# Graph network: edge-masked attention, then two layers of relational graph convolution

A Trainium2 kernel in Tile, and a series of changes to it. Each change is traced through the code, then its result is given.

Edge lists are turned into cell addresses on the vector engine, and gpsimd scatters mask values and edge counts into DRAM tables while PE runs the attention projections. The scores and softmax follow head pair by head pair, then the output projection; near the end of the head pairs the count tables are loaded into `A`, one 384 by 384 block for each of six relations. `add_up` and `share` divide each block by its column counts, and `mix` combines the six into the four bases of `At`, which the two convolution layers multiply with the node features. `manual_schedule` keeps PE, gpsimd, the sync queue and the vector engine in the order of the code. Each pool tag has a fixed number of slots, a PSUM bank tag has one, and a new tile waits until every access to the tile that holds its slot is done.

## The inputs

The reference program's inputs, by name, type and shape:

~~~text
x: float32 [384, 1024]
src: int32 [12672]
dst: int32 [12672]
edge_type_5: int32 [12672]
edge_type_6: int32 [12672]
L0_gnn_edge_type_weights: float32 [4]
L0_gnn_wq: float32 [1024, 1024]
L0_gnn_bq: float32 [1024]
L0_gnn_wk: float32 [1024, 1024]
L0_gnn_bk: float32 [1024]
L0_gnn_wv: float32 [1024, 1024]
L0_gnn_bv: float32 [1024]
L0_gnn_wiq: float32 [1024, 1024]
L0_gnn_biq: float32 [1024]
L0_gnn_wik: float32 [1024, 1024]
L0_gnn_bik: float32 [1024]
L0_gnn_wiv: float32 [1024, 1024]
L0_gnn_biv: float32 [1024]
L0_gnn_wo: float32 [1024, 1024]
L0_gnn_bo: float32 [1024]
L1_gnn_w_in: float32 [1024, 768]
L1_gnn_b_in: float32 [768]
L1_gnn_basis: float32 [2, 4, 768, 768]
L1_gnn_comp: float32 [2, 6, 4]
L1_gnn_root: float32 [2, 768, 768]
L1_gnn_conv_bias: float32 [2, 768]
L1_gnn_bn_gamma: float32 [2, 768]
L1_gnn_bn_beta: float32 [2, 768]
L1_gnn_w_out: float32 [768, 1024]
L1_gnn_b_out: float32 [1024]
L1_gnn_ln_gamma: float32 [1024]
L1_gnn_ln_beta: float32 [1024]
~~~

## The kernel

This version passes the check below. Parts that the changes do not touch are left out, as marked.

~~~python
import math
from contextlib import ExitStack
import numpy as np
import concourse.bass as bass
import concourse.tile as tile
from concourse import mybir
from concourse._compat import with_exitstack
F32 = mybir.dt.float32
F16 = mybir.dt.float16
BF16 = mybir.dt.bfloat16
I32 = mybir.dt.int32
AF = mybir.ActivationFunctionType
ALU = mybir.AluOpType
P = 128
N = 384
NT = N // P
E = 12672
EC = E // P
D = 1024
KD = D // P
H = 16
HD = D // H
DC = 768
KC = DC // P
HC = DC // 2
HN = N // 2
R = 6
B = 4
L = 2
LN_EPS = 1e-5
BN_EPS = 1e-5
NEG = -1e30
MT = 4
PER = 27
PAD = MT * PER
DEALT = 7
PIECES = (0, 1, 3, 6, 9, 12, 15, 18, 21, 24, PER)
MCELLS, ACELLS = N * N, N * R * N
BQ, BK, BV, BIQ, BIK, BIV, B_IN, CB, GAM, BET, NCOL = 0, 8, 16, 24, 32, 40, 48, 54, 66, 78, 90
R_BO, R_BOUT, R_LNG, R_LNB = range(4)
@with_exitstack
def gnn_kernel(ctx: ExitStack, tc: tile.TileContext, out, x, edges, chunks, cols, rows, small,
               wq, wk, wv, wiq, wik, wiv, wo, w_in, basis, root, w_out):
    nc = tc.nc
    PSUM = bass.MemoryType.PSUM
    ctx.enter_context(tc.manual_schedule(engines={mybir.EngineType.PE, mybir.EngineType.Pool, mybir.EngineType.SP,
                                                  mybir.EngineType.DVE}))
    const = ctx.enter_context(tc.tile_pool(name="const", bufs=1))
    wpool = ctx.enter_context(tc.tile_pool(name="wpool", bufs=5))
    keep = ctx.enter_context(tc.tile_pool(name="keep", bufs=1))
    tiny = ctx.enter_context(tc.tile_pool(name="tiny", bufs=4))
    tables = ctx.enter_context(tc.tile_pool(name="tables", bufs=1, space=bass.MemoryType.DRAM))
    psum = ctx.enter_context(tc.tile_pool(name="psum", bufs=1, space=PSUM))
    ring = list(range(8))
    def bank(i, name):
        return psum.tile([P, 512], F32, tag=f"bank{i}", name=name)
    def next_bank(name, among=range(8)):
        i = next(i for i in ring if i in among)
        ring.remove(i)
        ring.append(i)
        return bank(i, name)
    def wload(src, name):
        w = wpool.tile([P, *src.shape[1:]], F32, tag="w", name=name)
        nc.sync.dma_start(w, src)
        return w
    turn = [0]
    def evacuate(dst, src, bias=None, relu=False):
        turn[0] ^= 1
        if turn[0]:
            if relu:
                nc.scalar.activation(dst, src, AF.Relu, bias=0.0 if bias is None else bias)
            elif bias is not None:
                nc.scalar.activation(dst, src, AF.Identity, bias=bias)
            else:
                nc.scalar.copy(dst, src)
        elif relu:
            if bias is None:
                nc.vector.tensor_scalar(dst, src, 0.0, None, ALU.max)
            else:
                nc.vector.tensor_scalar(dst, src, bias, 0.0, ALU.add, ALU.max)
        elif bias is not None:
            nc.vector.tensor_scalar(dst, src, bias, None, ALU.add)
        else:
            nc.vector.tensor_copy(dst, src)
    x_sb = keep.tile([P, NT, D], F32, name="x_sb")
    for t in range(NT):
        nc.sync.dma_start(x_sb[:, t, :], x[t * P:(t + 1) * P, :])
    nat = const.tile([EC, 3, P], I32, name="nat")
    nc.sync.dma_start(nat, chunks)
    cell_n = const.tile([EC, P], F32, name="cell_n")
    keys_n = const.tile([EC, P], I32, name="keys_n")
    cols_sb = const.tile([P, NCOL], F32, name="cols_sb")
    nc.scalar.dma_start(cols_sb, cols)
    small_sb = const.tile([P, 52], F32, name="small_sb")
    jp = const.tile([P, P], I32, name="jp")
    nc.gpsimd.iota(jp, pattern=[[1, P]], base=0, channel_multiplier=-1)
    ident = const.tile([P, P], F32, name="ident")
    nc.vector.tensor_scalar(ident, jp, 0.0, None, ALU.is_equal)
    ones = const.tile([P, P], F32, name="ones")
    nc.gpsimd.memset(ones, 1.0)
    hT = keep.tile([P, KD, N], F32, tag="hT", name="hT")
# ... lines 102 to 104 left out
    mask8 = keep.tile([P, NT, N], F32, tag="mask8", name="mask8")
    def row_sums(src, n=2):
        st = tiny.tile([P, 4, 6], F32, tag="st", name="st")[:, :n, :]
        for j in range(n):
            nc.vector.bn_stats(st[:, j, :], src(j))
        return st
    def row_spread(st):
        mv = tiny.tile([P, 2], F32, tag="mv", name="mv")
        nc.vector.bn_aggr(mv, st.rearrange("p a b -> p (a b)"))
        sd = tiny.tile([P, 1], F32, tag="sd", name="sd")
        nc.vector.tensor_scalar(sd, mv[:, 1:2], LN_EPS, None, ALU.add)
        nc.scalar.activation(sd, sd, AF.Sqrt)
        return mv, sd
    def spread_of_x(t):
        return row_spread(row_sums(lambda j: x_sb[:, t, j * 512:(j + 1) * 512]))
    def norm(t, h, mv, sd, parts=1):
        nc.vector.reciprocal(sd, sd)
        for cs in np.split(np.arange(D), parts):
            cs = slice(cs[0], cs[-1] + 1)
            nc.vector.tensor_scalar(h[:, cs], x_sb[:, t, cs], mv[:, 0:1], sd, ALU.subtract, ALU.mult)
    def relu_T(dst, t, h, turns=(None, None)):
        for k in range(0, KD, 4):
            ps = next_bank("ps_h")
            for j in range(4):
                nc.tensor.transpose(ps[:, j * P:(j + 1) * P], h[:, (k + j) * P:(k + j + 1) * P], ident)
            if turns[k // 4] is not None:
                turn[0] = turns[k // 4]
            evacuate(dst[:, k:k + 4, t * P:(t + 1) * P], ps.rearrange("p (k n) -> p k n", k=4), relu=True)
    mtab = [tables.tile([MCELLS + P, 1], F32, name=f"mtab{i}") for i in range(MT)]
    atab = [tables.tile([ACELLS + P, 1], F32, name=f"atab{i}") for i in range(2)]
    keys_d = tables.tile([PAD, P], I32, name="keys_d")
    def edge_steps(ep, none, zero):
        edges_i = ep.tile([P, 4, EC], I32, name="edges_i")
        nc.sync.dma_start(edges_i, edges)
        nc.sync.dma_start(small_sb, small.to_broadcast([P, 52]))
        def clear_mask(i):
            nc.sync.dma_start(mtab[i][:MCELLS, :].rearrange("(p f) o -> p (f o)", p=P), none)
        clear_mask(0)
        clear_mask(1)
        yield
        own = ep.tile([P, 2, PAD], F32, name="own")
        sr = ep.tile([P, EC], F32, name="sr")
        key = ep.tile([P, EC], F32, name="key")
        nc.vector.scalar_tensor_tensor(own[:, 0, :EC], edges_i[:, 0, :], float(N), edges_i[:, 1, :], ALU.mult, ALU.add)
        nc.vector.scalar_tensor_tensor(key, own[:, 0, :EC], 8.0, edges_i[:, 3, :], ALU.mult, ALU.add)
        nc.vector.scalar_tensor_tensor(sr, edges_i[:, 0, :], float(R), edges_i[:, 3, :], ALU.mult, ALU.add)
        nc.vector.scalar_tensor_tensor(own[:, 1, :EC], sr, float(N), edges_i[:, 1, :], ALU.mult, ALU.add)
        part = ep.tile([P, 1], F32, name="part")
        nc.vector.tensor_scalar(part, jp[:, 0:1], -1.0, None, ALU.mult)
        away = ep.tile([P, 2, PAD], F32, name="away")
        for i, n in ((0, MCELLS), (1, ACELLS)):
            nc.vector.tensor_scalar(away[:, i, :EC], own[:, i, :EC], part, -1.0, ALU.subtract, ALU.mult)
            nc.vector.tensor_scalar(away[:, i, :EC], away[:, i, :EC], float(n), None, ALU.add)
        later = ep.tile([P, P], F32, name="later")
        nc.vector.tensor_scalar(later, jp, 0.0, None, ALU.is_gt)
        weigh = ep.tile([P, P], F32, name="weigh")
        nc.vector.tensor_scalar(weigh, later, 1023.0, 1.0, ALU.mult, ALU.add)
        sp = ep.tile([P, 3, 4], F32, name="sp")
# ... lines 163 to 168 left out
        code = ep.tile([P, EC], I32, name="code")
        nc.vector.tensor_scalar(code, edges_i[:, 2, :], 3.0, None, ALU.add)
        nc.vector.tensor_scalar(code, code, 3, None, ALU.bitwise_and)
        pick = ep.tile([P, EC], F32, name="pick")
        m_val = const.tile([P, EC], F32, name="m_val")
# ... lines 174 to 177 left out
        count = const.tile([P, 2, PAD], F32, name="count")
        at = const.tile([P, 2, PAD], I32, name="at")
        def tables_in(r):
            return MT if r < EC - (MT - 1) * PER else MT - 1
        def find_cells(p):
            r0, r1 = PIECES[p:p + 2]
            nt = tables_in(r0)
            keys, cells = [ep.tile([P, MT * 3, P], I32, tag=tag, name=tag, bufs=bufs)[:, :nt * (r1 - r0)]
                           for tag, bufs in (("keys", 3), ("cells", 1))]
            nc.sync.dma_start(keys.rearrange("p (j c) n -> p j (c n)", j=nt),
                              keys_d.rearrange("(j c) n -> j (c n)", j=MT)[None, :nt, r0 * P:r1 * P]
                              .to_broadcast([P, nt, (r1 - r0) * P]))
            nc.vector.tensor_scalar(cells, keys, 3, None, ALU.logical_shift_right)
            def rounds(v):
                return v.rearrange("p (j c) -> p j c", j=MT)[:, :nt, r0:r1]
            def find(i, row, mine, times, least):
                for n in range(nt * (r1 - r0)):
                    c = n // (r1 - r0) * PER + r0 + n % (r1 - r0)
                    same = ep.tile([P, P], F32, tag="same", name="same", bufs=2)
                    nc.vector.scalar_tensor_tensor(same, row[:, n, :], mine[:, c:c + 1], times,
                                                   ALU.is_equal, ALU.mult, accum_out=count[:, i, c:c + 1])
                off = ep.tile([P, MT, 3], F32, tag="off", name="off", bufs=2)[:, :nt, :r1 - r0]
                nc.vector.scalar_tensor_tensor(off, rounds(count[:, i, :]), least, rounds(away[:, i, :]),
                                               ALU.is_ge, ALU.mult)
                nc.vector.tensor_tensor(rounds(at[:, i, :]), off, rounds(own[:, i, :]), ALU.add)
            find(0, cells, own[:, 0, :], later, 1.0)
            return lambda: find(1, keys, key, weigh, 1024.0)
        def put_mask(c):
            nc.gpsimd.indirect_dma_start(mtab[c // PER][:, :], bass.IndirectOffsetOnAxis(at[:, 0, c:c + 1], 0),
                                         m_val[:, c:c + 1], None)
        def put_count():
            i, c = next(counts)
            nc.gpsimd.indirect_dma_start(atab[0 if i < 18 - DEALT else i % 2][:, :],
                                         bass.IndirectOffsetOnAxis(at[:, 1, c:c + 1], 0),
                                         count[:, 1, c:c + 1], None, compute_op=ALU.add)
        def clear(i, r):
            nc.sync.dma_start(atab[i][:ACELLS, :].rearrange("(r p f) o -> r p (f o)", p=P, r=R)[r], zero)
        counts = enumerate(j * PER + r for r in range(PER) for j in range(tables_in(r)))
        def put_rounds(p):
            for r in range(*PIECES[p:p + 2]):
                for j in range(tables_in(r)):
                    put_mask(j * PER + r)
                if r >= DEALT:
                    put_count()
        rest = [find_cells(0)]
# ... lines 223 to 228 left out
            find_more()
        rest = []
        for step in range(2, 18):
            yield
            if rest:
                rest.pop()()
            for i in {5: (0,), 6: (1,), 7: (2, 3), 8: (4, 5)}.get(step, (step - 4,) if 10 <= step < 16 else ()):
                clear(i // R, i % R)
            if step in (3, 6, 8, 10, 12, 14, 16):
                rest.append(find_cells(max(3, step // 2 + 1)))
            for p in {8: (3,), 9: (4,), 10: (5,), 11: (6,), 16: (7, 8), 17: (9,)}.get(step, ()):
                put_rounds(p)
        yield
        for i in range(EC - PER + DEALT):
            put_count()
            if i == 1:
                V = [mask8] + [ep.tile([P, NT, N], F32, tag=f"V{j}", name=f"V{j}") for j in range(1, MT)]
                for v, tab in zip(V, mtab):
                    nc.gpsimd.dma_start(v, tab[:MCELLS, :].rearrange("(t p d) o -> p t (d o)", p=P, t=NT))
                for v in V[1:]:
                    given = ep.tile([P, NT, N], F32, tag="given", name="given")
                    nc.vector.tensor_scalar(given, v, 4.0 * NEG, None, ALU.is_gt)
                    nc.vector.copy_predicated(mask8, given.bitcast(I32), v)
                for n in range(NT):
                    blk = mask8[:, n, n * P:(n + 1) * P]
                    bare = ep.tile([P, P], F32, tag="bare", name="bare", bufs=2)
                    nc.vector.scalar_tensor_tensor(bare, blk, 4.0 * NEG, ident, ALU.is_lt, ALU.mult)
                    nc.vector.copy_predicated(blk, bare.bitcast(I32), sp[:, 2, 3:4].to_broadcast([P, P]))
    A = None
    def mix(l, r, At, bs=range(B)):
        for b in bs:
            w = small_sb[:, 4 + (l * R + r) * B + b:][:, :1]
            if r == 0:
                nc.scalar.activation(At[:, b], A[:, r], AF.Identity, scale=w)
            else:
                nc.vector.scalar_tensor_tensor(At[:, b], A[:, r], w, At[:, b], ALU.mult, ALU.add)
    sums = {}
    def add_up(r):
        sums[r] = late.tile([P, N], F32, tag="sum", name="sum", bufs=4)
        nc.gpsimd.tensor_tensor(sums[r], A[:, r, 0, :], A[:, r, 1, :], ALU.add)
        nc.gpsimd.tensor_tensor(sums[r], sums[r], A[:, r, 2, :], ALU.add)
    def share(r):
        ps = next_bank("ps_cnt", ring[1:])
        nc.tensor.matmul(ps[:, :N], ones, sums[r], start=True, stop=True)
        rn = late.tile([P, N], F32, tag="rn", name="rn", bufs=2)
        nc.vector.tensor_scalar(rn, ps[:, :N], 1.0, None, ALU.max)
        nc.vector.reciprocal(rn, rn)
        nc.vector.tensor_tensor(A[:, r], A[:, r], rn[:, None, :].to_broadcast([P, NT, N]), ALU.mult)
        if r + 4 < R:
            add_up(r + 4)
    with ExitStack() as inner:
        ap = inner.enter_context(tc.tile_pool(name="attn", bufs=2))
        def act_tile(name):
            return ap.tile([P, KD, N], F32, tag="T", name=name, bufs=4)
        def quarter(X, i, j):
            return X[:, i * 4:i * 4 + 4, j * HN:(j + 1) * HN]
        def node_sum(T, i, X, dst):
            a, b = {1: (quarter(X, 0, 1), quarter(X, 0, 0)), 2: (quarter(X, 1, 1), T.get(1)),
                    3: (quarter(X, 1, 1), quarter(X, 0, 1)), 4: (quarter(X, 1, 0), T.get(2))}[i]
            nc.vector.tensor_tensor(dst, a, b, ALU.subtract)
            T[i] = dst
        def output_sums(a, S):
            for i, x, y, op in ((0, a[1][0], a[1][1], ALU.add), (1, S[:, 0], a[0][0], ALU.subtract),
                                (2, a[0][0], a[1][0], ALU.subtract), (3, a[0][1], S[:, 1], ALU.subtract)):
                nc.vector.tensor_tensor(S[:, i], x, y, op)
            return S
        def multiply(ps, a, b, start=False):
            for k in range(4):
                nc.tensor.matmul(ps, a[:, k, :], b[:, k, :], start=start and k == 0, stop=(k == 3),
                                 skip_group_check=not start)
        def open_banks(name):
            pb, pc, pa = [next_bank(name)[:, :HN] for _ in range(3)]
            return pa, pb, pc
        def project(w, src, bias, name, on_part=None, on_start=None):
# ... lines 303 to 323 left out
        def fill(n):
            for _ in range(n):
                if next(steps, "end") == "end":
                    break
        boB = ap.tile([P, D], F32, name="boB", bufs=1)
        with tc.tile_pool(name="edge", bufs=1, side="right") as ep:
            none = ep.tile([P, NT * N], F32, tag="V1", name="none")
            nc.gpsimd.memset(none, 8.0 * NEG)
            zero = ep.tile([P, NT * N], F32, tag="V2", name="zero")
            nc.gpsimd.memset(zero, 0.0)
            xn = ap.tile([P, NT, D], F32, tag="T", name="xn", bufs=4)
            with tc.manual_schedule(engines={mybir.EngineType.Activation}):
                def norm_on_act(t, mv, sd):
                    nc.vector.reciprocal(sd, sd)
                    off = tiny.tile([P, 1], F32, tag="off1", name="off1")
                    nc.vector.scalar_tensor_tensor(off, mv[:, 0:1], -1.0, sd, ALU.mult, ALU.mult)
                    nc.scalar.activation(xn[:, t, :], x_sb[:, t, :], AF.Identity, bias=off, scale=sd)
# ... lines 341 to 353 left out
            def last_chunk():
                with tc.manual_schedule(engines={mybir.EngineType.Activation}):
                    relu_T(hT, 2, xn[:, 2, :], (1, 0))
            T = {}
            def sum_tile(i):
                return ep.tile([P, 4, HN], F32, tag=f"T{i}", name="T")
            plan = [(*i, part) for i in (("q2", wiq, BIQ), ("k", wk, BK), ("k2", wik, BIK), ("v", wv, BV)) for part in range(4)]
            loaded, S = [], []
            def prepare():
                name, w, _, part = plan[len(loaded)]
                wt_ = wload(w[part], f"w_{name}")
                loaded.append([[wt_[:, i * 4:i * 4 + 4, o * P:(o + 1) * P] for i in range(2)] for o in range(2)])
                S.append(output_sums(loaded[-1], ep.tile([P, 4, 4, P], F32, tag="S", name="S", bufs=2)))
            def sums_of_q(part, q):
                if part == 3:
                    prepare()
                for i in {2: (1,), 3: (2, 3, 4)}.get(part, ()):
                    node_sum(T, i, q, sum_tile(i))
# ... lines 372 to 375 left out
            for n, (name, w, bias, part) in enumerate(plan):
# ... lines 377 to 395 left out
                nc.scalar.activation(quads[0][1], pa, AF.Identity, bias=bs[0])
                multiply(pb, a[0][1], quarter(src, 1, 0), True)
                nc.vector.tensor_tensor(quads[0][0], quads[0][0], pb, ALU.add)
                ends = part == 3 and name != "v"
                follow = dst if name == "k" else hT
                if ends:
                    node_sum(T, 1, follow, sum_tile(1))
                multiply(pa, s[:, 2], T[3])
                nc.vector.tensor_tensor(quads[1][1], quads[1][1], pa, ALU.add)
                multiply(pc, s[:, 3], quarter(src, 1, 1))
                nc.vector.tensor_tensor(quads[0][1], quads[0][1], pc, ALU.add)
                if ends:
                    node_sum(T, 2, follow, sum_tile(2))
                    node_sum(T, 3, follow, sum_tile(3))
                def rest(pa=pa, a=a, t=T[4], out=quads[1][0], b=bs[1], follow=follow if ends else None):
                    multiply(pa, a[1][1], t)
                    nc.scalar.activation(out, pa, AF.Identity, bias=b)
                    if follow is not None:
                        node_sum(T, 4, follow, sum_tile(4))
                if name == "v" and part < NT:
                    nc.vector.tensor_tensor(x_sb[:, part, :], x_sb[:, part, :], boB, ALU.add)
            rest()
            q2, k2, v = made["q2"], made["k2"], made["v"]
            v2 = ap.tile([P, NT, D], F32, tag="T", name="v2", bufs=4)
            def second_v(half, t, w):
                ps = next_bank("ps_v2", (4, 5, 6, 7))
                for k in range(KD):
                    nc.tensor.matmul(ps, v[:, k, t * P:(t + 1) * P], w[k // 4][:, k % 4, :],
                                     start=(k == 0), stop=(k == KD - 1))
                return lambda: nc.scalar.copy(v2[:, t, half * 512:(half + 1) * 512], ps)
            for half in range(2):
                w = [wload(wiv[half, j], "w_v2") for j in range(2)]
                for t in range(NT - 2 * half):
                    second_v(half, t, w)()
            fill(1000)
        late = ctx.enter_context(tc.tile_pool(name="late", bufs=1, side="right"))
        soft_stack = ExitStack()
        soft = soft_stack.enter_context(tc.tile_pool(name="soft", bufs=1, side="right"))
        At = late.tile([P, B, NT, N], F32, name="At")
        A = late.tile([P, R, NT, N], F32, tag="A", name="A")
        prA = keep.tile([P, KD, N], F32, tag="hT", name="prA")
        prB = soft.tile([P, KD, N], F32, name="prB")
        w_o = [[wload(wo[half, j], "w_o") for j in range(2)] for half in range(2)]
        attT = act_tile("attT")
        scale = 1.0 / math.sqrt(HD)
        STEPS = (H // 2) * NT
        def pair(g):
            return g // NT, g % NT
        def probs(g):
            i = g % 8
            return (prA if i < 4 else prB)[:, 2 * (i % 4):2 * (i % 4) + 2, :]
        score = {}
        def scores(g):
            hc, t = pair(g)
            score[g] = [bank(g % 2 * 2 + j, "ps_s") for j in range(2)]
            for j in range(2):
                ho = slice(j * HD, (j + 1) * HD)
                nc.tensor.matmul(score[g][j][:, :N], q2[ho, hc, t * P:(t + 1) * P], k2[ho, hc, :],
                                 start=True, stop=True)
        total = {}
        def exponents(g):
            t = g % NT
            total[g] = tiny.tile([P, 2], F32, tag="total", name="total")
            tops = tiny.tile([P, 2], F32, tag="top", name="top")
            s = []
            for j, ps in enumerate(score.pop(g)):
                s.append(soft.tile([P, N], F32, tag="s", name="s", bufs=4))
                nc.vector.tensor_tensor_reduce(s[j], ps[:, :N], mask8[:, t, :], -scale, 3.0e38,
                                               ALU.add, ALU.min, tops[:, j:j + 1])
            for j in range(2):
                nc.scalar.activation(probs(g)[:, j, :], s[j], AF.Exp, bias=tops[:, j:j + 1], scale=-1.0,
                                     accum_out=total[g][:, j:j + 1])
        def normalise(g):
            inv = tiny.tile([P, 2], F32, tag="inv", name="inv")
            nc.vector.reciprocal(inv, total.pop(g))
            for j in range(2):
                nc.vector.tensor_scalar(probs(g)[:, j, :], probs(g)[:, j, :], inv[:, j:j + 1], None, ALU.mult)
        def turned(g):
            return At[:, g % 4, 0:2, :]
        def turn_probs(g):
            p, m = pair(g)
            for j in range(2):
                ps = next_bank("ps_pT", (4, 5, 6))
                for t in range(NT):
                    nc.tensor.transpose(ps[:, t * P:(t + 1) * P], probs(NT * p + t)[:, j, m * P:(m + 1) * P], ident)
                (nc.scalar.copy if j else nc.vector.tensor_copy)(turned(g)[:, j, :], ps[:, :N])
        pso = {}
        def gather(g):
            p, m = pair(g)
            if m == 0:
                pso[p] = bank(7, "ps_o")
            for j in range(2):
                h = 2 * p + j
                nc.tensor.matmul(pso[p][j * HD:(j + 1) * HD, :N], v2[:, m, h * HD:(h + 1) * HD], turned(g)[:, j, :],
                                 start=(m == 0), stop=(m == NT - 1))
            if m == NT - 1:
                nc.scalar.activation(attT[:, p, :], pso.pop(p)[:, :N], AF.Identity, bias=cols_sb[:, BIV + p:BIV + p + 1])
        def multiply_o(ps, t, half, ks):
            for k in ks:
                nc.tensor.matmul(ps, attT[:, k, t * P:(t + 1) * P], w_o[half][k // 4][:, k % 4, :],
                                 start=(k == 0), stop=(k == KD - 1))
        LEAD = 5
        for f in (0, 2):
            scores(f)
            scores(f + 1)
            put_v = second_v(1, f // 2 + 1, w)
            for i in (f, f + 1):
                exponents(i)
                if i:
                    normalise(i - 1)
            put_v()
        scores(4)
        scores(5)
        exponents(4)
        normalise(3)
        for g in range(STEPS + 1):
# ... lines 512 to 520 left out
            if g == STEPS:
                ps_y = [next_bank("ps_y", range(7)) for _ in range(2)]
                multiply_o(ps_y[0], 0, 0, range(KD - 1))
            if g > 0:
                gather(g - 1)
            if f + 2 == STEPS:
                w_x = [act_tile("w_x") for _ in range(2)]
                for half in range(2):
                    nc.sync.dma_start(w_x[half], w_in[half])
                tabs = [tab[:ACELLS, :].rearrange("(t p r d) o -> r p t (d o)", p=P, r=R, t=NT) for tab in atab]
                w_first = [wload(basis[0, 0, part], "w_c") for part in range(3)]
                w_first += [wload(basis[0, 1, part], "w_c") for part in range(2)]
                for r in range(2):
                    nc.sync.dma_start(A[:, r], tabs[0][r])
                for r in range(R):
                    nc.gpsimd.dma_start(A[:, r], tabs[1][r], accum_op=ALU.add)
                    if r + 2 < R:
                        nc.gpsimd.dma_start(A[:, r + 2], tabs[0][r + 2])
                    if 0 < r < 5:
                        add_up(r - 1)
        soft_stack.close()
        xtp = ctx.enter_context(tc.tile_pool(name="xtp", bufs=2, side="right"))
        spare = xtp.tile([P, 3, 4, HN], F32, tag="XT", name="spare")
        XT = xtp.tile([P, KC, N], F32, tag="XT", name="XT")
        T4 = keep.tile([P, 4, HN], F32, tag="mask8", name="T4")
        T = {}
        S = At.rearrange("p b t n -> p (b t n)")
        S = [S[:, i * 2048:(i + 1) * 2048].rearrange("p (i k o) -> p i k o", i=4, k=4) for i in range(2)]
        a = [[[w_x[oc // 3][:, i * 4:i * 4 + 4, oc % 3 * P:(oc % 3 + 1) * P] for i in range(2)]
              for oc in (2 * p, 2 * p + 1)] for p in range(3)]
        h2T = keep.tile([P, KD, N], F32, tag="hT", name="h2T")
        xn = ap.tile([P, NT, D], F32, tag="T", name="xn", bufs=4)
        for t in range(NT):
            last = t == NT - 1
            for half in range(2):
                hs = slice(half * 512, (half + 1) * 512)
                if last and half:
                    for j in range(2):
                        ps = next_bank("ps_y")[:, :256]
                        cs = slice(j * 256, (j + 1) * 256)
                        for k in range(KD):
                            nc.tensor.matmul(ps, attT[:, k, t * P:(t + 1) * P], w_o[1][k // 4][:, k % 4, cs],
                                             start=(k == 0), stop=(k == KD - 1))
                        add_y(512 + j * 256, ps)
# ... lines 565 to 573 left out
                if half == 0:
                    st = tiny.tile([P, 4, 6], F32, tag="st", name="st")
                def add_y(c0, ps):
                    cs = slice(c0, c0 + ps.shape[1])
                    nc.vector.tensor_tensor(x_sb[:, t, cs], ps, x_sb[:, t, cs], ALU.add)
                    for c in range(c0, cs.stop, 256):
                        nc.vector.bn_stats(st[:, c // 256, :], x_sb[:, t, c:c + 256])
# ... lines 581 to 589 left out
        def first_products(p):
            pa, pb, _ = banks[p]
            multiply(pa, a[p][0][0], quarter(h2T, 0, 0), True)
            multiply(pb, a[p][0][1], quarter(h2T, 1, 0), True)
# ... lines 594 to 600 left out
        for p in range(3):
# ... lines 602 to 608 left out
            def add_up_quad(quad, ps):
                nc.vector.tensor_tensor(quad, quad, ps, ALU.add)
                nc.scalar.activation(quad, quad, AF.Relu)
# ... lines 612 to 622 left out
            if p == 0:
                output_sums(a[2], S[0])
            def rest(pa=pa, x=a[p][1][1], quad=quads[1][0], b=bs[1]):
                multiply(pa, x, T[4])
                nc.scalar.activation(quad, pa, AF.Relu, bias=b)
        rest()
    with tc.tile_pool(name="conv", bufs=1) as cp:
        def block(X, n, i):
            return X.rearrange("p (c i) n -> p i c n", i=2)[:, i, :, n * P:(n + 1) * P]
        def node_sums(X):
            S = cp.tile([P, 4, 3, P], F32, tag="S", name="S")
            for i, a, b, op in ((0, block(X, 1, 0), block(X, 1, 1), ALU.add), (1, S[:, 0], block(X, 0, 0), ALU.subtract),
                                (2, block(X, 0, 0), block(X, 1, 0), ALU.subtract),
                                (3, block(X, 0, 1), S[:, 1], ALU.subtract)):
                nc.vector.tensor_tensor(S[:, i], a, b, op)
            return S
        def weight_sums(w):
            T13 = keep.tile([P, 3, 2, HC], F32, tag="hT", name="T13")
            T2 = keep.tile([P, 3, HC], F32, tag="mask8", name="T2")
            for c in range(3):
                nc.vector.tensor_tensor(T13[:, c], w[c][:, :, HC:], w[c][:, 0, :].rearrange("p (o d) -> p o d", o=2),
                                        ALU.subtract)
                nc.vector.tensor_tensor(T2[:, c], w[c][:, 1, HC:], T13[:, c, 0], ALU.subtract)
            return T13[:, :, 0], T2, T13[:, :, 1]
        def last_sums(w, T2):
            T4 = cp.tile([P, 3, HC], F32, tag="T4", name="T4")
            for c in range(3):
                nc.vector.tensor_tensor(T4[:, c], w[c][:, 1, :HC], T2[:, c], ALU.subtract)
            return T4
        w_first = [w_first[:3], w_first[3:]]
        def load_basis(l, b):
            w = w_first.pop(0) if w_first else []
            return w + [wload(basis[l, b, part], "w_c") for part in range(len(w), 3)]
        def shares(*rs):
            return lambda: [share(r) for r in rs]
        def mixes(l, r, *bs):
            return lambda: mix(l, r, At, bs)
        between = {(0, 1, 0): shares(0), (0, 1, 1): shares(1), (0, 1, 2): lambda: mix(0, 0, At),
                   (0, 1, 4): mixes(0, 1, 0, 1), (0, 2, 0): shares(2), (0, 2, 2): shares(3),
                   (0, 2, 4): mixes(0, 2, 0, 1), (0, 3, 0): shares(4), (0, 3, 1): shares(5),
                   (0, 3, 4): lambda: [mix(0, r, At, (0, 1)) for r in (3, 4, 5)],
                   **{(0, 4, r): mixes(0, r, 2, 3) for r in range(1, R)},
                   (1, 0, 0): mixes(1, 0, 0, 1, 2, 3)}
        for i in range(10):
            between[1, (i + 1) // 3, (i + 1) % 3] = mixes(1, 1 + i // 2, *((0, 1), (2, 3))[i % 2])
        def go_between(*site):
            between.pop(site, lambda: None)()
        S = node_sums(XT)
        w = load_basis(0, 0)
        T = weight_sums(w)
        for l in range(L):
            H_ = cp.tile([P, B, NT, DC], F32, tag="H", name="H")
            rest = lambda: None
            for b in range(B):
                hs = [[H_[:, b, n, i * HC:(i + 1) * HC] for i in range(2)] for n in range(NT)]
                pe, pf, pb, pc, pa = [next_bank("ps_g")[:, :N] for _ in range(5)]
                kept = ring[-2:]
                def times(ps, x, y, start=False):
                    for c in range(3):
                        nc.tensor.matmul(ps, x[:, c], y(c), start=start and c == 0, stop=(c == 2),
                                         skip_group_check=not start)
                for c in range(3):
                    for ps, n, i, o, first in ((pa, 0, 0, 0, True), (pe, 2, 0, 0, True), (pf, 2, 0, 1, True),
                                               (pb, 0, 1, 0, True), (pe, 2, 1, 0, False), (pf, 2, 1, 1, False)):
                        nc.tensor.matmul(ps, block(XT, n, i)[:, c], w[c][:, i, o * HC:(o + 1) * HC],
                                         start=(first and c == 0), stop=(c == 2 and (i == 1 or ps is pa)))
# ... lines 689 to 703 left out
                nc.vector.tensor_tensor(hs[1][1], hs[1][1], pa, ALU.add)
                def rest(pa=pa, X=XT, T4=T4, dst=hs[1][0]):
                    times(pa, block(X, 1, 1), lambda c: T4[:, c])
                    nc.scalar.copy(dst, pa)
                if b + 1 < B:
                    w = load_basis(l, b + 1)
                    T = weight_sums(w)
                go_between(l, b, 4)
            w = [wload(root[l, part], "w_c") for part in range(3)]
            XN = xtp.tile([P, KC, N], F32, tag="XT", name="XN")
            pr = [next_bank("ps_c", [i for i in range(8) if i not in kept])[:, :N] for _ in range(KC)]
            for k in range(KC):
                for o in range(KC):
                    nc.tensor.matmul(pr[o], w[k // 2][:, k % 2, o * P:(o + 1) * P], XT[:, k, :], start=(k == 0),
                                     stop=(k == KC - 1))
                if k == 0:
                    rest()
                go_between(l, B, k)
            room2 = keep.tile([P, KD * N], F32, tag="hT", name="room2")
            spaces = [room2[:, 2304:]]
            if l + 1 < L:
                spaces += [v.rearrange("p i k o -> p (i k o)")[:, i * 768:(i + 1) * 768] for v, n in
                           ((cp.tile([P, 4, 3, P], F32, tag="S", name="sums"), 2),
                            (wpool.tile([P, 2, 6, P], F32, tag="w", name="sums"), 2)) for i in range(n)]
                spaces.append(cp.tile([P, 3, HC], F32, tag="T4", name="sums").rearrange("p c d -> p (c d)")[:, :768])
                w = load_basis(l + 1, 0)
            else:
                room = late.tile([P, R * NT * N], F32, tag="A", name="room")
                spaces += [room[:, 3 * D + i * 768:3 * D + (i + 1) * 768] for i in range(5)]
                rowsB = room[:, :3 * D].rearrange("p (j d) -> p j d", j=3)
                for j, r in enumerate((R_BOUT, R_LNG, R_LNB)):
                    nc.scalar.dma_start(rowsB[:, j, :], rows[r:r + 1, :].to_broadcast([P, D]))
            def measure(o):
                nc.vector.tensor_tensor(XN[:, o, :], XN[:, o, :], XT[:, o, :], ALU.add)
                st = tiny.tile([P, 6], F32, tag="stb", name="stb")
                nc.vector.bn_stats(st, XN[:, o, :])
                mv = tiny.tile([P, 2], F32, tag="mvb", name="mvb")
                nc.vector.bn_aggr(mv, st)
                sc = tiny.tile([P, 3], F32, tag="sc", name="sc")
                nc.vector.tensor_scalar(sc[:, 0:1], mv[:, 1:2], BN_EPS, None, ALU.add)
                nc.scalar.activation(sc[:, 0:1], sc[:, 0:1], AF.Sqrt)
                return o, mv, sc
            def normalise_layer(o, mv, sc):
                c = l * KC + o
                nc.vector.reciprocal(sc[:, 0:1], sc[:, 0:1])
                nc.vector.tensor_tensor(sc[:, 1:2], sc[:, 0:1], cols_sb[:, GAM + c:GAM + c + 1], ALU.mult)
                nc.vector.tensor_tensor(sc[:, 2:3], mv[:, 0:1], sc[:, 1:2], ALU.mult)
                nc.vector.tensor_tensor(sc[:, 2:3], cols_sb[:, BET + c:BET + c + 1], sc[:, 2:3], ALU.subtract)
                nc.vector.tensor_scalar(XN[:, o, :], XN[:, o, :], sc[:, 1:2], sc[:, 2:3], ALU.mult, ALU.add)
            def begin(o):
                c = l * KC + o
                nc.scalar.activation(XN[:, o, :], pr[o], AF.Identity, bias=cols_sb[:, CB + c:CB + c + 1])
            def h(o, i):
                return H_.rearrange("p b n d -> p (b n) d")[:, i * 6:i * 6 + 6, o * P:(o + 1) * P]
            def q(i, j):
                return At.rearrange("p b n d -> p (b n) d")[:, i * 6:i * 6 + 6, j * HN:(j + 1) * HN]
            def times(ps, x, y, start=False, stop=True):
                for c in range(6):
                    nc.tensor.matmul(ps, x[:, c], y[:, c], start=start and c == 0, stop=stop and c == 5,
                                     skip_group_check=True)
            T1, T2 = [room2[:, i * 1152:(i + 1) * 1152].rearrange("p (c d) -> p c d", c=6) for i in range(2)]
            T4 = keep.tile([P, 6, HN], F32, tag="mask8", name="T4")
# ... lines 766 to 771 left out
            def feature_sums(p):
                s0, s1, s3 = spaces[p % 2 * 3:][:3]
                o0, o1 = 2 * p, 2 * p + 1
                S.append((s0, s1, h(o1, 0), s3))
                for dst, x, y, op in ((s0, h(o1, 0), h(o1, 1), ALU.add), (s1, s0, h(o0, 0), ALU.subtract),
                                      (h(o1, 0), h(o0, 0), h(o1, 0), ALU.subtract),
                                      (s3, h(o0, 1), s1, ALU.subtract)):
                    nc.vector.tensor_tensor(dst, x, y, op)
                    yield
            S = []
# ... lines 782 to 784 left out
            def take(o, j, ps):
                dst = XN[:, o, j * HN:(j + 1) * HN]
                nc.vector.tensor_tensor(dst, dst, ps, ALU.add)
            def rectify(o):
                nc.scalar.activation(XN[:, o, :], XN[:, o, :], AF.Relu)
                return o
            def first_of(p):
                pa = next_bank("ps_c", range(8))[:, :HN]
                times(pa, h(2 * p, 0), q(0, 0), True)
                return pa
# ... lines 795 to 838 left out
            XT = XN
            if l + 1 < L:
                S = node_sums(XT)
                T = weight_sums(w)
# ... lines 843 to 845 left out
        hf_ = cp.tile([P, NT, D], F32, tag="H", name="hf")
        for t in range(NT):
# ... lines 848 to 857 left out
            st = tiny.tile([P, 4, 6], F32, tag="st", name="st")
# ... lines 859 to 870 left out
def _by_outputs(w, n):
    *lead, i, o = w.shape
    w = w.reshape(*lead, i // P, P, n, o // n)
    m = len(lead)
    return w.transpose(*range(m), m + 2, m + 1, m, m + 3)
def _by_rows(w, n):
    *lead, i, o = w.shape
    w = w.reshape(*lead, n, i // P // n, P, o)
    m = len(lead)
    return w.transpose(*range(m), m, m + 2, m + 1, m + 3)
def _by_inputs(w):
    i, o = w.shape
    return w.reshape(2, i // P // 2, P, 2, o // 2).transpose(3, 0, 2, 1, 4)
def _column(v):
    return v.reshape(-1, P).T
def kernel(**inputs):
# ... lines 887 to 910 left out
    args = [nc.dram_tensor(k, v.shape, mybir.dt.from_np(v.dtype), kind="ExternalInput").ap()
            for k, v in arrays.items()]
    out = nc.dram_tensor("out", (N, D), F32, kind="ExternalOutput").ap()
# ... lines 914 to 917 left out
~~~

## The check

Each version is built for the chip and then run in the instruction-level simulator with its race detector on. The run must end, and the outputs must be finite and agree with the reference within bounds. A version can fail by a data race (a PSUM bank conflict among them), a semaphore race, a deadlock, NaN or inf, wrong values, a read of memory that it has not written, or a refusal by the build. The simulator fills memory that was never written with NaN and refuses most reads of bytes that still belong to an earlier tile. Tile gives a tile its slot at its first write; tiles of one tag take their slots in the order in which the code first writes them, while other ready work may be reordered; a deadlock over slots is found when the kernel is built.

## Change 1, to the kernel above

~~~diff
--- before.py
+++ after.py
@@ -131,7 +131,7 @@
                 turn[0] = turns[k // 4]
             evacuate(dst[:, k:k + 4, t * P:(t + 1) * P], ps.rearrange("p (k n) -> p k n", k=4), relu=True)
     mtab = [tables.tile([MCELLS + P, 1], F32, name=f"mtab{i}") for i in range(MT)]
-    atab = [tables.tile([ACELLS + P, 1], F32, name=f"atab{i}") for i in range(2)]
+    atab = [tables.tile([ACELLS + P, 1], F32, name=f"atab{i}") for i in range(3)]
     keys_d = tables.tile([PAD, P], I32, name="keys_d")
     def edge_steps(ep, none, zero):
         edges_i = ep.tile([P, 4, EC], I32, name="edges_i")
@@ -207,7 +207,8 @@
                                          m_val[:, c:c + 1], None)
         def put_count():
             i, c = next(counts)
-            nc.gpsimd.indirect_dma_start(atab[0 if i < 18 - DEALT else i % 2][:, :],
+            tab = atab[0 if i < 18 - DEALT else i % 3 if i < EC - 6 else i % 2]
+            nc.gpsimd.indirect_dma_start(tab[:, :],
                                          bass.IndirectOffsetOnAxis(at[:, 1, c:c + 1], 0),
                                          count[:, 1, c:c + 1], None, compute_op=ALU.add)
         def clear(i, r):
@@ -232,7 +233,7 @@
             yield
             if rest:
                 rest.pop()()
-            for i in {5: (0,), 6: (1,), 7: (2, 3), 8: (4, 5)}.get(step, (step - 4,) if 10 <= step < 16 else ()):
+            for i in {5: (0,), 6: (1,), 7: (2, 3), 8: (4, 5)}.get(step, (step - 4, step + 2) if 10 <= step < 16 else ()):
                 clear(i // R, i % R)
             if step in (3, 6, 8, 10, 12, 14, 16):
                 rest.append(find_cells(max(3, step // 2 + 1)))
@@ -264,18 +265,22 @@
                 nc.vector.scalar_tensor_tensor(At[:, b], A[:, r], w, At[:, b], ALU.mult, ALU.add)
     sums = {}
     def add_up(r):
-        sums[r] = late.tile([P, N], F32, tag="sum", name="sum", bufs=4)
+        sums[r] = late.tile([P, N], F32, tag="sum", name="sum", bufs=2)
         nc.gpsimd.tensor_tensor(sums[r], A[:, r, 0, :], A[:, r, 1, :], ALU.add)
         nc.gpsimd.tensor_tensor(sums[r], sums[r], A[:, r, 2, :], ALU.add)
+    def add_tables(*rs):
+        for r, i in rs:
+            nc.gpsimd.dma_start(A[:, r], tabs[i][r], accum_op=ALU.add)
     def share(r):
         ps = next_bank("ps_cnt", ring[1:])
         nc.tensor.matmul(ps[:, :N], ones, sums[r], start=True, stop=True)
         rn = late.tile([P, N], F32, tag="rn", name="rn", bufs=2)
         nc.vector.tensor_scalar(rn, ps[:, :N], 1.0, None, ALU.max)
         nc.vector.reciprocal(rn, rn)
-        nc.vector.tensor_tensor(A[:, r], A[:, r], rn[:, None, :].to_broadcast([P, NT, N]), ALU.mult)
-        if r + 4 < R:
-            add_up(r + 4)
+        nc.gpsimd.tensor_tensor(A[:, r], A[:, r], rn[:, None, :].to_broadcast([P, NT, N]), ALU.mult)
+        add_tables(*{0: ((3, 1), (4, 0)), 1: ((5, 0), (4, 1)), 2: ((5, 1),)}.get(r, ()))
+        if r + 2 < R:
+            add_up(r + 2)
     with ExitStack() as inner:
         ap = inner.enter_context(tc.tile_pool(name="attn", bufs=2))
         def act_tile(name):
@@ -657,11 +662,13 @@
             return lambda: [share(r) for r in rs]
         def mixes(l, r, *bs):
             return lambda: mix(l, r, At, bs)
-        between = {(0, 1, 0): shares(0), (0, 1, 1): shares(1), (0, 1, 2): lambda: mix(0, 0, At),
-                   (0, 1, 4): mixes(0, 1, 0, 1), (0, 2, 0): shares(2), (0, 2, 2): shares(3),
-                   (0, 2, 4): mixes(0, 2, 0, 1), (0, 3, 0): shares(4), (0, 3, 1): shares(5),
-                   (0, 3, 4): lambda: [mix(0, r, At, (0, 1)) for r in (3, 4, 5)],
-                   **{(0, 4, r): mixes(0, r, 2, 3) for r in range(1, R)},
+        between = {(0, 0, 2): shares(0), (0, 0, 4): shares(1),
+                   (0, 1, 0): lambda: mix(0, 0, At), (0, 1, 1): lambda: (share(2), mix(0, 1, At, (0, 1))),
+                   (0, 1, 2): mixes(0, 1, 2, 3), (0, 1, 4): shares(3),
+                   (0, 2, 0): mixes(0, 2, 0, 1), (0, 2, 1): mixes(0, 2, 2, 3), (0, 2, 2): shares(4),
+                   (0, 2, 4): lambda: (share(5), mix(0, 3, At, (0, 1))),
+                   (0, 3, 0): mixes(0, 3, 2, 3), (0, 3, 1): mixes(0, 4, 0, 1), (0, 3, 2): mixes(0, 4, 2, 3),
+                   (0, 3, 4): mixes(0, 5, 0, 1), (0, 4, 1): mixes(0, 5, 2, 3),
                    (1, 0, 0): mixes(1, 0, 0, 1, 2, 3)}
         for i in range(10):
             between[1, (i + 1) // 3, (i + 1) % 3] = mixes(1, 1 + i // 2, *((0, 1), (2, 3))[i % 2])
~~~

The change adds a third count table, deals and clears it, moves share's scaling to gpsimd, adds add_tables calls to share, cuts the sum tag to two buffers and reorders between. Two things are to be checked: whether A[:, r] receives the counts of atab[0], atab[1] and atab[2] exactly once each, and whether the sums[r] that share(r) reads covers the complete A[:, r].

`put_count` sends counts 0 to 10 to `atab[0]` and then follows `i % 3` while `i < EC - 6`, that is below 93. The remainder is 2 for 11, 14 and on to 92, so 28 of the 99 count columns go to `atab[2]`. The load block still writes `A[:, r]` from `tabs[0][r]` and adds `tabs[1][r]`. The calls of `add_tables` in `share` carry (3, 1), (4, 0), (5, 0), (4, 1) and (5, 1): every table index is 0 or 1. The 28 columns never enter `A`.

`share(0)` reads the `sums[0]` of the load block, and `share(1)` reads its `sums[1]`. `sums[2]` to `sums[5]` are made, the first two for the second time, two shares before their use, after the extra additions and before the scaling. Each sum therefore matches its block as it stands, but the block lacks a table.

The extra calls are a second fault: relation 3 receives table 1 twice. The missing table is met first, since it already falsifies `A[:, 0]` before `share(0)`. The shares are finite and wrong.

Verdict: it gives wrong values.

Result: the version gave wrong values.

~~~text
output 0 (384, 1024): relative error 4.909e-01 (under 2e-2 is asked for); farthest at (46, 45): -4.524593353271484 for 1.4644849300384521
~~~

## Change 2, to the kernel above

~~~diff
--- before.py
+++ after.py
@@ -264,9 +264,12 @@
                 nc.vector.scalar_tensor_tensor(At[:, b], A[:, r], w, At[:, b], ALU.mult, ALU.add)
     sums = {}
     def add_up(r):
-        sums[r] = late.tile([P, N], F32, tag="sum", name="sum", bufs=4)
+        sums[r] = late.tile([P, N], F32, tag="sum", name="sum", bufs=2)
         nc.gpsimd.tensor_tensor(sums[r], A[:, r, 0, :], A[:, r, 1, :], ALU.add)
         nc.gpsimd.tensor_tensor(sums[r], sums[r], A[:, r, 2, :], ALU.add)
+    def add_tables(*rs):
+        for r, i in rs:
+            nc.gpsimd.dma_start(A[:, r], tabs[i][r], accum_op=ALU.add)
     def share(r):
         ps = next_bank("ps_cnt", ring[1:])
         nc.tensor.matmul(ps[:, :N], ones, sums[r], start=True, stop=True)
~~~

The change cuts the sum tag from four buffers to two and defines add_tables, a helper that adds count tables into A. Two things are to be checked: whether the matmul in share(0) that frees the slot of sums[0] is independent of all that gpsimd issues from add_up(2) on, and whether each sums[r] keeps its values until share(r) has read it.

In the load block gpsimd issues `add_up(r - 1)` for r = 1 to 4. `sums[0]` and `sums[1]` fill the two slots, so `add_up(2)` waits for the matmul of `share(0)`. Behind it on gpsimd stand the additions into `A[:, 4]` and `A[:, 5]`, `add_up(3)`, and the `add_up(4)` that `share(0)` issues after its matmul. All of these write `A` or later sums. The matmul reads `ones`, set at the top, and `sums[0]`, complete since r = 1. The readers of `A` in `between` begin with `share(0)` at (0, 1, 0), so its matmul needs none of the waiting work.

The two slots then alternate. `sums[2]` follows the matmul of `share(0)`, `sums[3]` that of `share(1)` at (0, 1, 1), `sums[4]` that of `share(2)` at (0, 2, 0), and `sums[5]` that of `share(3)` at (0, 2, 2). Each older sum is read before its bytes change hands, and shares 4 and 5 come later still. `add_tables` is a new name, so no older line calls it, and its `def` issues nothing.

Verdict: it passes the check.

Result: the version passed the check.

## Change 3, to the kernel above

~~~diff
--- before.py
+++ after.py
@@ -416,17 +416,73 @@
                     nc.vector.tensor_tensor(x_sb[:, part, :], x_sb[:, part, :], boB, ALU.add)
             rest()
             q2, k2, v = made["q2"], made["k2"], made["v"]
+            wv2 = [[wload(wiv[half, j], "w_v2") for j in range(2)] for half in range(2)]
+            def va(i, j):
+                return v[:, j * 4:j * 4 + 4, i * P:(i + 1) * P]
+            def vb(half, i, j):
+                return wv2[half][i][:, :, j * 256:(j + 1) * 256]
+            VS = [sum_tile(i).rearrange("p k n -> p (k n)")[:, :512].rearrange("p (k n) -> p k n", k=4)
+                  for i in (1, 2, 3, 4)]
+            for dst, a, b, op in ((VS[0], va(1, 0), va(1, 1), ALU.add), (VS[1], VS[0], va(0, 0), ALU.subtract),
+                                  (VS[2], va(0, 0), va(1, 0), ALU.subtract), (VS[3], va(0, 1), VS[1], ALU.subtract)):
+                nc.vector.tensor_tensor(dst, a, b, op)
+            def output_weights(half):
+                T1, T2, T4 = [ep.tile([P, 4, 256], F32, tag=tag, name="T", bufs=bufs) for tag, bufs in
+                              ((("keys", 3),) * 3, (("S", 2), ("S", 2), ("cells", 1)))[half]]
+                T3 = vb(half, 0, 1)
+                for dst, a, b in ((T1, vb(half, 0, 1), vb(half, 0, 0)), (T2, vb(half, 1, 1), T1),
+                                  (T3, vb(half, 1, 1), vb(half, 0, 1)), (T4, vb(half, 1, 0), T2)):
+                    nc.vector.tensor_tensor(dst, a, b, ALU.subtract)
+                return T1, T2, T3, T4
             v2 = ap.tile([P, NT, D], F32, tag="T", name="v2", bufs=4)
-            def second_v(half, t, w):
-                ps = next_bank("ps_v2", (4, 5, 6, 7))
+            VT = [output_weights(half) for half in range(2)]
+            vbanks = [[bank(i, "ps_v2") for i in range(3)], [next_bank("ps_v2", (4, 5, 6, 7)) for _ in range(3)]]
+            def v_out(half, i, j):
+                c = half * 512 + j * 256
+                return v2[:, i, c:c + 256]
+            def second_v(half):
+                ps = next_bank("ps_v2", (4, 5, 6, 7)) if half else bank(3, "ps_v2")
                 for k in range(KD):
-                    nc.tensor.matmul(ps, v[:, k, t * P:(t + 1) * P], w[k // 4][:, k % 4, :],
+                    nc.tensor.matmul(ps, v[:, k, 2 * P:], wv2[half][k // 4][:, k % 4, :],
                                      start=(k == 0), stop=(k == KD - 1))
-                return lambda: nc.scalar.copy(v2[:, t, half * 512:(half + 1) * 512], ps)
-            for half in range(2):
-                w = [wload(wiv[half, j], "w_v2") for j in range(2)]
-                for t in range(NT - 2 * half):
-                    second_v(half, t, w)()
+                return lambda: nc.scalar.copy(v2[:, 2, half * 512:(half + 1) * 512], ps)
+            def add_out(half, i, j, ps):
+                nc.vector.tensor_tensor(v_out(half, i, j), v_out(half, i, j), ps, ALU.add)
+            def v_products(half):
+                pa, pb, pc = [ps[:, :256] for ps in vbanks[half]]
+                T1, T2, T3, T4 = VT[half]
+                multiply(pa, va(0, 0), vb(half, 0, 0), True)
+                nc.scalar.copy(v_out(half, 0, 0), pa)
+                yield
+                multiply(pb, va(0, 1), vb(half, 1, 0), True)
+                add_out(half, 0, 0, pb)
+                yield
+                multiply(pc, VS[0], T1, True)
+                nc.scalar.copy(v_out(half, 1, 1), pc)
+                yield
+                multiply(pa, VS[1], T2)
+                nc.scalar.copy(v_out(half, 0, 1), pa)
+                yield
+                multiply(pc, VS[3], vb(half, 1, 1))
+                add_out(half, 0, 1, pc)
+                yield
+                pd = bank(3, "ps_v2")[:, :256] if half == 0 else next_bank("ps_v2", (4, 5, 6, 7))[:, :256]
+                multiply(pd, va(1, 1), T4, True)
+                multiply(pa, VS[2], T3)
+                def last():
+                    nc.scalar.copy(v_out(half, 1, 0), pa)
+                    add_out(half, 1, 1, pa)
+                    add_out(half, 1, 0, pd)
+                yield last
+            first, second = v_products(0), v_products(1)
+            next(first)
+            next(first)
+            second_v(0)()
+            for _ in range(3):
+                next(first)
+            next(first)()
+            for _ in range(5):
+                next(second)
             fill(1000)
         late = ctx.enter_context(tc.tile_pool(name="late", bufs=1, side="right"))
         soft_stack = ExitStack()
@@ -498,7 +554,7 @@
         for f in (0, 2):
             scores(f)
             scores(f + 1)
-            put_v = second_v(1, f // 2 + 1, w)
+            put_v = next(second) if f else second_v(1)
             for i in (f, f + 1):
                 exponents(i)
                 if i:
~~~

The change computes the first two node blocks of v2 by seven block products per half instead of eight, with the last step of half 1 inside the score loop. Two things are to be checked: whether wv2[half] still holds the loaded weights when second_v(half) reads it, and whether the tiles of ep that the last next(second) reads are still live there.

`output_weights` sets `T3 = vb(half, 0, 1)` and subtracts into it, so columns 256 to 511 of `wv2[half][0]` become differences. `VT` does this for both halves before `second_v(half)` reads all 512 columns. The third node block of `v2` would come out wrong, but only in a program that has been built.

Five `next(second)` run inside the edge pool. The sixth, at f = 2, multiplies by `T4` (tag `cells`) and `VS[2]` (tag `T3`), both tiles of `ep`, after that pool has closed. `late` and `soft` open on the same `side="right"`, so the first write of `s` in `soft` waits until the tiles of `ep` have been read.

PE's order is `scores(0)`, `scores(1)`, `second_v(1)`, `scores(2)`, `scores(3)`, then those multiplies. `scores(2)` needs bank 0, whose one slot `scores(0)` holds until `exponents(0)` reads it. `exponents(0)` writes `s`, so it waits for the multiplies, and they stand behind `scores(2)`. The circle closes when the kernel is built, before any value exists.

Verdict: it deadlocks.

Result: the version deadlocked.

~~~text
DeadlockException: Deadlock detected!
Tile ps_s_2422 (needed by I-2424, InstMatmult from kernel.py::509) is waiting for a slot of tag 'bank0' of pool 'psum' (bufs=1); all of that tag's slots are held by ps_s_2384.
If the tiles on a line above must be live at the same time, raise bufs= for their tag or give some of them another tag.
  line 970, in kernel: with tile.TileContext(nc) as tc:
~~~

## Change 4, on top of change 2

~~~diff
--- before.py
+++ after.py
@@ -131,7 +131,7 @@
                 turn[0] = turns[k // 4]
             evacuate(dst[:, k:k + 4, t * P:(t + 1) * P], ps.rearrange("p (k n) -> p k n", k=4), relu=True)
     mtab = [tables.tile([MCELLS + P, 1], F32, name=f"mtab{i}") for i in range(MT)]
-    atab = [tables.tile([ACELLS + P, 1], F32, name=f"atab{i}") for i in range(2)]
+    atab = [tables.tile([ACELLS + P, 1], F32, name=f"atab{i}") for i in range(3)]
     keys_d = tables.tile([PAD, P], I32, name="keys_d")
     def edge_steps(ep, none, zero):
         edges_i = ep.tile([P, 4, EC], I32, name="edges_i")
@@ -207,7 +207,8 @@
                                          m_val[:, c:c + 1], None)
         def put_count():
             i, c = next(counts)
-            nc.gpsimd.indirect_dma_start(atab[0 if i < 18 - DEALT else i % 2][:, :],
+            tab = atab[0 if i < 18 - DEALT else i % 3 if i < EC - 6 else i % 2]
+            nc.gpsimd.indirect_dma_start(tab[:, :],
                                          bass.IndirectOffsetOnAxis(at[:, 1, c:c + 1], 0),
                                          count[:, 1, c:c + 1], None, compute_op=ALU.add)
         def clear(i, r):
@@ -276,9 +277,10 @@
         rn = late.tile([P, N], F32, tag="rn", name="rn", bufs=2)
         nc.vector.tensor_scalar(rn, ps[:, :N], 1.0, None, ALU.max)
         nc.vector.reciprocal(rn, rn)
-        nc.vector.tensor_tensor(A[:, r], A[:, r], rn[:, None, :].to_broadcast([P, NT, N]), ALU.mult)
-        if r + 4 < R:
-            add_up(r + 4)
+        nc.gpsimd.tensor_tensor(A[:, r], A[:, r], rn[:, None, :].to_broadcast([P, NT, N]), ALU.mult)
+        add_tables(*{0: ((3, 1), (4, 0)), 1: ((5, 0), (4, 1)), 2: ((5, 1),)}.get(r, ()))
+        if r + 2 < R:
+            add_up(r + 2)
     with ExitStack() as inner:
         ap = inner.enter_context(tc.tile_pool(name="attn", bufs=2))
         def act_tile(name):
@@ -533,14 +535,12 @@
                 tabs = [tab[:ACELLS, :].rearrange("(t p r d) o -> r p t (d o)", p=P, r=R, t=NT) for tab in atab]
                 w_first = [wload(basis[0, 0, part], "w_c") for part in range(3)]
                 w_first += [wload(basis[0, 1, part], "w_c") for part in range(2)]
-                for r in range(2):
-                    nc.sync.dma_start(A[:, r], tabs[0][r])
                 for r in range(R):
-                    nc.gpsimd.dma_start(A[:, r], tabs[1][r], accum_op=ALU.add)
-                    if r + 2 < R:
-                        nc.gpsimd.dma_start(A[:, r + 2], tabs[0][r + 2])
-                    if 0 < r < 5:
-                        add_up(r - 1)
+                    nc.sync.dma_start(A[:, r], tabs[2][r])
+                add_tables((0, 0), (1, 0), (0, 1), (2, 0), (1, 1))
+                add_up(0)
+                add_tables((3, 0), (2, 1))
+                add_up(1)
         soft_stack.close()
         xtp = ctx.enter_context(tc.tile_pool(name="xtp", bufs=2, side="right"))
         spare = xtp.tile([P, 3, 4, HN], F32, tag="XT", name="spare")
@@ -660,11 +660,13 @@
             return lambda: [share(r) for r in rs]
         def mixes(l, r, *bs):
             return lambda: mix(l, r, At, bs)
-        between = {(0, 1, 0): shares(0), (0, 1, 1): shares(1), (0, 1, 2): lambda: mix(0, 0, At),
-                   (0, 1, 4): mixes(0, 1, 0, 1), (0, 2, 0): shares(2), (0, 2, 2): shares(3),
-                   (0, 2, 4): mixes(0, 2, 0, 1), (0, 3, 0): shares(4), (0, 3, 1): shares(5),
-                   (0, 3, 4): lambda: [mix(0, r, At, (0, 1)) for r in (3, 4, 5)],
-                   **{(0, 4, r): mixes(0, r, 2, 3) for r in range(1, R)},
+        between = {(0, 0, 2): shares(0), (0, 0, 4): shares(1),
+                   (0, 1, 0): lambda: mix(0, 0, At), (0, 1, 1): lambda: (share(2), mix(0, 1, At, (0, 1))),
+                   (0, 1, 2): mixes(0, 1, 2, 3), (0, 1, 4): shares(3),
+                   (0, 2, 0): mixes(0, 2, 0, 1), (0, 2, 1): mixes(0, 2, 2, 3), (0, 2, 2): shares(4),
+                   (0, 2, 4): lambda: (share(5), mix(0, 3, At, (0, 1))),
+                   (0, 3, 0): mixes(0, 3, 2, 3), (0, 3, 1): mixes(0, 4, 0, 1), (0, 3, 2): mixes(0, 4, 2, 3),
+                   (0, 3, 4): mixes(0, 5, 0, 1), (0, 4, 1): mixes(0, 5, 2, 3),
                    (1, 0, 0): mixes(1, 0, 0, 1, 2, 3)}
         for i in range(10):
             between[1, (i + 1) // 3, (i + 1) % 3] = mixes(1, 1 + i // 2, *((0, 1), (2, 3))[i % 2])
~~~

The change adds a third count table, loads A from it first, spreads the other table additions over share, moves share's scaling to gpsimd and reorders between. Two things are to be checked: whether A[:, r] holds all three tables exactly once when add_up(r) sums it, and whether every cell of atab[2] is zero before put_count first adds into it.

`nc.sync.dma_start(A[:, r], tabs[2][r])` starts every relation from the third table. (0, 0) and (0, 1) precede `add_up(0)`; (1, 0) and (1, 1) precede `add_up(1)`; (2, 0) and (2, 1) precede the `add_up(2)` in `share(0)`. Relations 3, 4 and 5 have both their pairs before the `add_up` in `share(1)`, `share(2)` and `share(3)`. Each pair occurs once, so the accounting holds.

`clear(i // R, i % R)` with R = 6 reaches table 2 for i = 12 to 17. The untouched step line gives 0 to 5 at steps 5 to 8 and `(step - 4,)`, which is 6 to 11, at steps 10 to 15: tables 0 and 1 only. From i = 11 to 92, `put_count` adds every third count into `atab[2]`. An accumulating DMA reads its destination before it writes, as the Trainium skill's page "DMA: Bandwidth & Descriptors" states, so NaN plus a count stays NaN. The load for r = 0 then reads 384 × 384 cells, all NaN.

Verdict: it produces NaN or inf.

Result: the version produced NaN or inf.

~~~text
NonfiniteError: atab2_122 has 147456 nan elements, 100%
~~~

## Change 5, to the kernel above

~~~diff
--- before.py
+++ after.py
@@ -264,7 +264,7 @@
                 nc.vector.scalar_tensor_tensor(At[:, b], A[:, r], w, At[:, b], ALU.mult, ALU.add)
     sums = {}
     def add_up(r):
-        sums[r] = late.tile([P, N], F32, tag="sum", name="sum", bufs=4)
+        sums[r] = late.tile([P, N], F32, tag="sum", name="sum", bufs=2)
         nc.gpsimd.tensor_tensor(sums[r], A[:, r, 0, :], A[:, r, 1, :], ALU.add)
         nc.gpsimd.tensor_tensor(sums[r], sums[r], A[:, r, 2, :], ALU.add)
     def share(r):
@@ -273,9 +273,9 @@
         rn = late.tile([P, N], F32, tag="rn", name="rn", bufs=2)
         nc.vector.tensor_scalar(rn, ps[:, :N], 1.0, None, ALU.max)
         nc.vector.reciprocal(rn, rn)
-        nc.vector.tensor_tensor(A[:, r], A[:, r], rn[:, None, :].to_broadcast([P, NT, N]), ALU.mult)
-        if r + 4 < R:
-            add_up(r + 4)
+        nc.gpsimd.tensor_tensor(A[:, r], A[:, r], rn[:, None, :].to_broadcast([P, NT, N]), ALU.mult)
+        if r + 2 < R:
+            add_up(r + 2)
     with ExitStack() as inner:
         ap = inner.enter_context(tc.tile_pool(name="attn", bufs=2))
         def act_tile(name):
~~~

The change cuts the sum tag to two buffers, moves share's scaling of A from vector to gpsimd and has share(r) call add_up(r + 2). Two things are to be checked: whether every add_up in gpsimd's order can get a sum slot without waiting on later gpsimd work, and whether the sums[r] that share(r) reads is taken from the complete, unscaled A[:, r].

In the load block gpsimd issues `add_up(0)` to `add_up(3)` over two slots. `add_up(2)` waits for the matmul of `share(0)` at (0, 1, 0). That matmul reads `ones` and the finished `sums[0]`. The scaling of `A[:, 0]` stands behind `add_up(3)`, which waits for the matmul of `share(1)` at (0, 1, 1), but the reader of the scaled block, `mix(0, 0, At)`, comes at (0, 1, 2), after that matmul too. `share(0)` and `share(1)` then make `sums[2]` and `sums[3]` anew; the tiles displaced have only their own adds to wait for. `add_up(4)` and `add_up(5)` need the matmuls of `share(2)` and `share(3)`, which stand just before them.

Both tables of all six relations are in `A` when the load block ends, and `add_up(r - 1)` there follows the addition for relation r - 1. `A[:, r]` is scaled only in `share(r)`, after its matmul, while `add_up(r + 2)` runs two shares ahead, on unscaled counts. `rn` lies in SBUF, which gpsimd can read. Its third tile waits for the scaling in `share(0)`, already ahead on gpsimd.

Verdict: it passes the check.

Result: the version passed the check.
